# A change to a kernel

A Trainium2 kernel in raw Bass. Each change is traced through the code before it is run; then its result is given, and at the end why.

## The inputs

From the reference program:

~~~python
kernel_name = 'mk_adj_preln_d1_adj_256_747664'
_drawn_inputs = setup_inputs
def setup_inputs(seed: int = 0):
    np.random.seed(seed)
    _w = jnp.asarray
    def _rec_inputs():
        import jax
        import jax.numpy as jnp
        _gk = jax.random.key(seed)
        x = -0.0005207 + 1.001 * jax.random.normal(jax.random.fold_in(_gk, 1), (8192, 256), jnp.float32)
        _a = jax.random.bernoulli(jax.random.fold_in(_gk, 2), 0.00195312, (8192, 8192))
        _a = jnp.logical_or(_a, jnp.swapaxes(_a, -1, -2))
        _a = jnp.logical_or(_a, jnp.eye(8192, dtype=bool))
        adj = _a.astype(jnp.int32)
        return x, adj
    x, adj = _rec_inputs()
    def _L0_gnn_setup():
        import jax, jax.numpy as jnp
        import numpy as np
        N, D, H = (8192, 256, 128)
        NEG_BIG = -1000000000.0
        LEAKY_SLOPE = 0.01
        key = jax.random.key(seed)
        ks = jax.random.split(key, 6)
        inlayer = jax.random.normal(ks[0], (N, D), jnp.float32)
        inlayer2 = jax.random.normal(ks[1], (N, D), jnp.float32)
        adj_mat = jax.random.randint(ks[2], (N, N), 0, 2, jnp.int32)
        W = jax.random.uniform(ks[3], (H, D), jnp.float32, -1.0, 1.0) * np.float32(np.sqrt(6.0 / (D + H)))
        b = jnp.zeros((H,), jnp.float32)
        w1 = jax.random.uniform(ks[4], (H,), jnp.float32, -1.0, 1.0) * np.float32(np.sqrt(6.0 / (H + 1)))
        b1 = jnp.zeros((1,), jnp.float32)
        w2 = jax.random.uniform(ks[5], (H,), jnp.float32, -1.0, 1.0) * np.float32(np.sqrt(6.0 / (H + 1)))
        b2 = jnp.zeros((1,), jnp.float32)
        return {'inlayer': inlayer, 'inlayer2': inlayer2, 'adj_mat': adj_mat, 'W': W, 'b': b, 'w1': w1, 'b1': b1, 'w2': w2, 'b2': b2}
    _L0_gnn_all = _L0_gnn_setup()
    _L0_gnn_in = {k: v for k, v in _L0_gnn_all.items() if k in ('inlayer2', 'W', 'b', 'w1', 'b1', 'w2', 'b2', )}
    del _L0_gnn_all
    return {
        "x": x,
        "adj": adj,
        "L0_gnn_inlayer2": _L0_gnn_in["inlayer2"],
        "L0_gnn_W": _L0_gnn_in["W"],
        "L0_gnn_b": _L0_gnn_in["b"],
        "L0_gnn_w1": _L0_gnn_in["w1"],
        "L0_gnn_b1": _L0_gnn_in["b1"],
        "L0_gnn_w2": _L0_gnn_in["w2"],
        "L0_gnn_b2": _L0_gnn_in["b2"],
    }
def setup_inputs(seed=0):
    import zlib
    import numpy as np
    out = dict(_drawn_inputs(seed))
    spreads = {'L0_gnn_b': (0.0, 0.657)}
    factors = {}
    for name, (base, spread) in spreads.items():
        noise = np.random.default_rng([zlib.crc32(name.encode()), seed]).standard_normal(out[name].shape)
        drawn = base * np.exp(spread * noise) if base else spread * noise
        out[name] = jnp.asarray(drawn.astype(out[name].dtype))
    for name, factor in factors.items():
        out[name] = (out[name] * factor).astype(out[name].dtype)
    return out
~~~

## The kernel

This version passes the check below. Parts that the changes do not touch are left out, as marked.

~~~python
from contextlib import ExitStack
import concourse.bass as bass
from concourse import mybir
ALU = mybir.AluOpType
ACT = mybir.ActivationFunctionType
AX = mybir.AxisListType
F32 = mybir.dt.float32
F16 = mybir.dt.float16
BF16 = mybir.dt.bfloat16
I32 = mybir.dt.int32
P = 128
B = 32
Q = P // B
SLOPE = 0.01
EPS = 1e-5
H_SCALE = 2.0 ** 11
W_SCALE = 2.0 ** 15
M_SCALE = 2.0 ** 17
def graph_attention(nc, x, adj, inlayer2, W, b, w1, b1, w2, b2, out):
    N, D = x.shape
    HID = W.shape[0]
    ROWS = N // P
    CHUNK = 4096
    NCH = N // CHUNK
    CQ = CHUNK // Q
    MC = CQ // B
    TS = 8
    NS = ROWS // TS
    SC = MC // TS
    SQ = TS * B
    DV = D + 1
    DVP = D + 32
    HALF = TS // 2
# ... lines 34 to 40 stand in the diff
    out_rows = out.rearrange("(i p) d -> i p d", p=P)
    x_q = x.rearrange("(c q k t s) d -> c k q s t d", c=NCH, q=Q, k=SC, t=TS)
    in2_q = inlayer2.rearrange("(c q k t s) d -> c k q s t d", c=NCH, q=Q, k=SC, t=TS)
    with ExitStack() as ctx:
        def sb(name, shape, dt):
            return ctx.enter_context(nc.sbuf_tensor(name, shape, dt))
        def sem(name):
            return ctx.enter_context(nc.semaphore(name))
        H = sb("H", [P, ROWS, 2, DVP], F16)
        b_word = sb("b_word", [P, NCH * CQ], F32)
        c_word = sb("c_word", [P, Q * ROWS], F32)
        c_f32 = sb("c_f32", [P, Q * ROWS], F32)
        adj_sb = sb("adj_sb", [P, NCH, Q * CQ], I32)
        mask = sb("mask", [P, NCH, Q * CQ], BF16)
        wgt = sb("wgt", [P, NCH, Q, CQ], F32)
        wT = sb("wT", [P, 4, TS, P], F32)
        x_res = sb("x_res", [P, 2, D], F32)
        o_room = sb("o_room", [P, HALF, D], F32)
        o_raw = o_room[:, 0:2, :]
        o_sb = o_room[:, 2:4, :]
        h_mean = sb("h_mean", [P, D], F32)
# ... lines 62 to 64 left out
        h_f32 = sb("h_f32", [P, HR - 1, HALF, D], F32)
# ... lines 66 to 71 left out
        cst = sb("cst", [P, 2], F32)
        f_col = sb("f_col", [P, ROWS, 2], F32)
        stats = sb("stats", [P, ROWS, 6], F32)
        mv = sb("mv", [P, ROWS, 2], F32)
        tiny = sb("tiny", [P, 8], F32)
        f2_rel = sb("f2_rel", [P, ROWS], F32)
# ... lines 78 to 83 stand in the diff
        minus_half = sb("minus_half", [P, TS], F32)
        rstd = sb("rstd", [P, ROWS], F32)
        D_big = sb("D_big", [P, ROWS], F32)
        D_inv = sb("D_inv", [P, ROWS], F32)
        D_parts = sb("D_parts", [P, ROWS, 2], F16)
        D_inv_parts = sb("D_inv_parts", [P, ROWS, 2], F16)
        h_mul = sb("h_mul", [P, ROWS], F32)
        h_add = sb("h_add", [P, ROWS], F32)
# ... lines 92 to 97 stand in the diff
        cst_ps = small[:, 0, 0:2]
        U_ps = small[:, 1, 0:2 * FM]
        fm_ps = small[0:1, 1, 256:256 + P]
        F_ps = small[:, 1, 384:385]
        hs_ps = small[0:2, 1, 0:D]
        def upper_half(words):
# ... lines 104 to 109 left out
        mask_room = mask[:, 1, :].bitcast(F32)
        f_rows = mask[:, 0, :].bitcast(F32)
        def matrix_room(i):
            return mask_room[:, D + i * P:D + (i + 1) * P]
        W_sb = mask_room[:, 0:D]
# ... lines 115 to 117 left out
        pick = mask_room[:, D + 3 * P:D + (3 + Q) * P].rearrange(
            "p (q i) -> p q i", q=Q)
        def in2_stage(k):
            slot = wgt[:, k // 2, :, :].rearrange("p g n -> p (g n)") if k < 4 else \
                adj_sb[:, (k - 4) // 2, :].bitcast(F32)
            return slot[:, (k % 2) * TS * D:(k % 2 + 1) * TS * D].rearrange("p (t d) -> p t d", d=D)
        def x_stage(k):
            strip_room = H[:, TS * k:TS * (k + 1), :, :].rearrange("p t a d -> p (t a d)").bitcast(F32)
            return strip_room[:, RAW:RAW + TS * D].rearrange("p (t d) -> p t d", d=D)
        def h_slot(n):
            return o_room[:, :, :] if n % HR == HR - 1 else h_f32[:, n % HR, :, :]
# ... lines 129 to 132 left out
        in2T = wT[:, :, :, :].rearrange("p (a e) t i -> p a (e t i)", e=2).rearrange(
            "p a (m n) -> p a m n", m=FM)
        f_cols = wgt[:, 1, 0:2, :].rearrange("p g n -> p (g n)")
        b_f32 = wgt[:, 1, 2:4, :].rearrange("p g n -> p (g n)")
        w_loaded = sem("w_loaded")
# ... lines 138 to 144 stand in the diff
        ones_ready = sem("ones_ready")
        b_rep_ready = sem("b_rep_ready")
        pick_ready = sem("pick_ready")
        w_rep_ready = sem("w_rep_ready")
        u_ps_ready = sem("u_ps_ready")
        cst_ps_ready = sem("cst_ps_ready")
        u_ready = sem("u_ready")
        in2T_ready = sem("in2T_ready")
# ... lines 153 to 160 left out
        f2_rel_ready = sem("f2_rel_ready")
        f_offset_ready = sem("f_offset_ready")
        b_ps_ready = sem("b_ps_ready")
        b_ready = sem("b_ready")
        low_ready = sem("low_ready")
        t_ps_ready = sem("t_ps_ready")
# ... lines 167 to 172 stand in the diff
        square_var_ready = sem("square_var_ready")
        var_ready = sem("var_ready")
        rstd_ready = sem("rstd_ready")
        h_affine_ready = sem("h_affine_ready")
# ... lines 177 to 187 stand in the diff
        mm_done = sem("mm_done")
        x_loaded = [sem(f"x_loaded{i}") for i in range(2)]
        fin_step = sem("fin_step")
        scaled = sem("scaled")
        pool_step = sem("pool_step")
# ... lines 193 to 195 left out
        def row_tiles(eng, body, ahead=0):
            body(0, 0, 0)
            for v in range(ahead):
                body(2 * v + 1, 1, v)
                body(2 * v + 2, 0, v + 1)
            with eng.Fori(ahead, ROWS // 2 - 1) as v:
                body(2 * v + 1, 1, v)
                body(2 * v + 2, 0, v + 1)
            body(ROWS - 1, 1, ROWS // 2 - 1)
        def is_row(I, n):
            return type(I) is int and I == n
        block = ctx.enter_context(nc.Block())
# ... lines 208 to 247 stand in the diff
                        sp.dma_start(x_res[:, par, :], x_rows[I]).then_inc(x_loaded[par], 16)
            row_tiles(sp, body, ahead=1)
            for i in range(2):
                sp.wait_ge(o_ready, ROWS - 1 + i)
                sp.dma_start(out_rows[ROWS - 2 + i], o_sb[:, i, :]).then_inc(o_stored[i], 16)
            for i in range(2):
                sp.wait_ge(o_stored[i], 16 * ROWS // 2)
        @block.gpsimd
        def _(pool):
            nc.gpsimd.memset(ident[:, :], 0.0).then_inc(zeroed, 1)
            nc.gpsimd.memset(minus_half[:, :], -0.5).then_inc(zeroed, 1)
# ... lines 259 to 287 stand in the diff
                pool.wait_ge(o_stored[par], 16 * half)
                pool.wait_ge(scaled, I + 1)
                pool.wait_ge(x_loaded[par], 16 * half + 16)
                nc.gpsimd.tensor_tensor(x_res[:, par, :], o_raw[:, par, :], x_res[:, par, :],
                                        ALU.add).then_inc(pool_step, 1)
                nc.gpsimd.tensor_scalar(o_sb[:, par, :], h_mean[:, :], no_nb[:, par:par + 1], None,
                                        ALU.mult).then_inc(pool_step, 1)
# ... lines 295 to 309 stand in the diff
        def _(act):
# ... lines 311 to 317 stand in the diff
            def b_of_chunk(c):
                act.wait_ge(b_ps_ready, c + 1)
                nc.scalar.activation(b_f32[:, c * CQ:(c + 1) * CQ], rp[:, c, :], ACT.Exp, scale=1.0 - SLOPE,
                                     bias=tiny[:, 3:4]).then_inc(b_ready, 1)
# ... lines 322 to 331 stand in the diff
                if not is_row(I, 0):
                    act.wait_ge(o_ready, I - 1)
                nc.scalar.activation(o_raw[:, par, :], acc[:, par, 0:D], ACT.Copy,
                                     scale=r_den[:, par:par + 1]).then_inc(scaled, 1)
            def values(n):
                act.wait_ge(h_affine_ready, n // 2 + 1)
# ... lines 338 to 400 stand in the diff
                        for g in range(Q):
                            mask_part(I, g, c)
                    scale_rows(I - 2, par, half - 1)
            row_tiles(act, body, ahead=1)
            for i in range(2):
                scale_rows(ROWS - 2 + i, i, ROWS // 2 - 1)
        @block.vector
        def _(dve):
            steps = [0]
            def then_wait(ins):
                steps[0] += 1
                ins.then_inc(dve_step, 1)
                dve.wait_ge(dve_step, steps[0])
            nc.vector.memset(ones[:, :], 1.0).then_inc(ones_ready, 1)
            then_wait(nc.vector.memset(quads[:, :], 0.0))
# ... lines 416 to 422 left out
            nc.vector.tensor_scalar(b_rep[:, :], ones[:, :], b_col[:, 0:1], None, ALU.mult).then_inc(b_rep_ready, 1)
            def turn_in2(k):
                dve.wait_ge(in2_loaded[k], 64)
                if k >= 2:
                    dve.wait_ge(f_done, k - 1)
                for e in range(2):
                    nc.vector.transpose(in2T[:, k % 2, :, :].rearrange("p m (t s) -> p t m s", t=TS)[
                                            :, HALF * e:HALF * (e + 1), :, :],
                                        in2_stage(k)[:, HALF * e:HALF * (e + 1), :]).then_inc(in2T_ready, 1)
            turn_in2(0)
            dve.wait_ge(u_ps_ready, 1)
            for a in range(Q):
                nc.vector.tensor_scalar(V[:, :, B * a:B * (a + 1)].rearrange("p m (o v) -> p m o v", o=2),
                                        U_ps.rearrange("p (m o) -> p m o", m=FM).unsqueeze(3)
                                        .broadcast_to([P, FM, 2, B // 2]),
                                        quads[:, B * a:B * a + 1], None, ALU.mult).then_inc(u_ready, 1)
            dve.wait_ge(cst_ps_ready, 1)
            nc.vector.tensor_copy(cst[:, :], cst_ps).then_inc(u_ready, 1)
# ... lines 441 to 446 left out
            nc.vector.tensor_reduce(same[:, :], ident[:, :].rearrange("p (q s) -> p s q", q=Q), AX.X,
                                    ALU.add).then_inc(pick_ready, 1)
            dve.wait_ge(pick_ready, Q + 1)
            nc.vector.tensor_scalar(f2_of[:, :], quads[:, :], same[:, B // 2:B // 2 + 1], None,
                                    ALU.mult).then_inc(f2_of_ready, 1)
            def chunk_f(c):
                at = slice(c * ROWS // NCH, (c + 1) * ROWS // NCH)
                dve.wait_ge(f_rows_ready, c + 1)
                dve.wait_ge(in2T_ready, 2 * SC)
                then_wait(nc.vector.transpose(f_cols[:, c * CQ:(c + 1) * CQ], f_rows[:, c * CQ:(c + 1) * CQ]))
                then_wait(nc.vector.tensor_copy(f_col[:, at, :], f_cols[:, c * CQ:(c + 1) * CQ].rearrange(
                    "p (j o v) -> p j o v", o=2, v=B // 2)[:, :, :, 0]))
                then_wait(nc.vector.reduce_max(tiny[:, 6 + c:7 + c], f_col[:, at, 1], AX.X))
                if c == 1:
                    nc.vector.tensor_tensor(tiny[:, 0:1], tiny[:, 6:7], tiny[:, 7:8], ALU.max).then_inc(f_max_part, 1)
# ... lines 462 to 469 stand in the diff
                dve.wait_ge(stats_ready, TS * (k - AS + 1))
                for j in range(TS * k, TS * (k + 1)):
                    ins = nc.vector.bn_aggr(out=mv[:, j, :], in_=stats[:, j, :])
                then_wait(ins)
# ... lines 474 to 514 stand in the diff
                                                      in1=upper_half(words), op0=ALU.mult, op1=ALU.subtract)
            def pack_b(c):
                dve.wait_ge(b_ready, c + 1)
# ... lines 518 to 527 stand in the diff
                if not (is_row(I, 0) and k < 4):
                    dve.wait_ge(mm_done, 8 * I + (k - 3) if k >= 3 else 8 * I - (3 - k))
                nc.vector.transpose(wT[:, k % 4, :, :].rearrange("p t (g r) -> p g t r", g=Q),
                                    wgt[:, c, :, s * SQ:(s + 1) * SQ]).then_inc(t_ready, 1)
            def finish_0(I, par, half):
                dve.wait_ge(mm_done, 8 * I + 8)
                if not is_row(I, 0):
                    dve.wait_ge(o_ready, I - 1)
                nc.vector.tensor_scalar(no_nb[:, par:par + 1], acc[:, par, D:DV], 0.0, None,
                                        ALU.is_equal).then_inc(fin_step, 1)
            def finish_1(I, par, half):
                dve.wait_ge(fin_step, 3 * I + 1)
                nc.vector.tensor_tensor(den[:, par:par + 1], acc[:, par, D:DV], no_nb[:, par:par + 1],
                                        ALU.add).then_inc(fin_step, 1)
# ... lines 542 to 574 stand in the diff
                    elif not is_row(I, ROWS - 1):
                        weights(I + 1, g, 0)
                for u in range(NS):
# ... lines 578 to 585 stand in the diff
                        if u == 4:
                            finish_previous(finish_2)
                    else:
                        next_weights(g, c)
# ... lines 590 to 607 stand in the diff
                                                ALU.mult).then_inc(h_sum_ready, 1)
                    if is_row(I, 1) and u == 2:
                        dve.wait_ge(h_mean_ps_ready, 1)
                        nc.vector.tensor_copy(h_mean[:, :], hm_ps).then_inc(h_mean_done, 1)
            row_tiles(dve, body, ahead=1)
            for step in (finish_0, finish_1, finish_2):
                step(ROWS - 1, 1, ROWS // 2 - 1)
        @block.tensor
        def _(pe):
# ... lines 617 to 626 left out
            def f_of_strip(k):
                pe.wait_ge(in2T_ready, 2 * (k + 1))
                for m in range(FM):
                    mm = pe.matmul(rp[:, k // SC, SQ * (k % SC):SQ * (k % SC + 1)], V[:, m, :], in2T[:, k % 2, m, :],
                                   start=(m == 0), stop=(m == FM - 1))
                mm.then_inc(f_done, 1)
            def b_exponents(c):
                pe.wait_ge(f_rows_ready, c + 1)
                for n in range(2):
                    mm = pe.matmul(rp[:, c, n * 512:(n + 1) * 512], f2_of[:, :],
                                   f_rows[:, c * CQ + n * 512:c * CQ + (n + 1) * 512], start=True, stop=True)
                mm.then_inc(b_ps_ready, 1)
            pe.wait_ge(u_ready, Q)
            for k in range(NS):
# ... lines 641 to 653 stand in the diff
                mm = pe.matmul(t_ps[:, ROWS * q:ROWS * (q + 1)], pick[:, q, :], low[:, :], start=True, stop=True)
            mm.then_inc(t_ps_ready, 1)
            def products(I, par, k):
                pe.wait_ge(t_ready, 8 * I + (k + 1))
                for t in range(TS):
                    j = TS * k + t
                    for part in range(2):
                        pe.matmul(acc[:, par, 0:DV], w_hi[:, k % 4, t, :], H[:, j, part, 0:DV],
                                  start=(j == 0 and part == 0), stop=False)
                    mm = pe.matmul(acc[:, par, 0:DV], w_lo[:, k % 4, t, :], H[:, j, 0, 0:DV],
# ... lines 664 to 669 stand in the diff
                                       start=(j == 0 and part == 0), stop=(j == ROWS - 1 and part == 1))
                return mm
            def body(I, par, half):
                for k in range(NS):
# ... lines 674 to 681 stand in the diff
                if is_row(I, 0):
                    mm.then_inc(h_sum_done, 1)
                    pe.wait_ge(h_sum_ready, 1)
                    pe.matmul(hm_ps, ones[0:2, :], h_sum[:, :], start=True, stop=True).then_inc(h_mean_ps_ready, 1)
            row_tiles(pe, body)
# ... lines 687 to 701 left out
~~~

## The check

Each version is built for the chip and then run in the instruction-level simulator with its race detector on. The run must end, and the outputs must be finite and agree with the reference within bounds. A version can fail by a data race, a semaphore race, a deadlock, NaN or inf, wrong values, a read of memory that it has not written, or a refusal by the build. The simulator fills memory that was never written with NaN and refuses most reads of bytes that still belong to an earlier tile.

## Change 1, to the kernel above

~~~diff
--- before.py
+++ after.py
@@ -34,7 +34,7 @@
     HR = 4
     RAW = (TS * 2 * DVP - TS * 2 * D) // 2
     FM = D // B
-    AS = 3
+    AS = 2
     assert HID == P and HALF == Q and D == 2 * P and NCH == 2 and SC == Q == 4 and NS == 8
     adj_q = adj.rearrange("(i g r) (c q n) -> i c q r g n", g=Q, r=B, q=Q, n=CQ)
     x_rows = x.rearrange("(i p) d -> i p d", p=P)
@@ -78,6 +78,8 @@
         t_row = sb("t_row", [P, ROWS], F32)
         low = sb("low", [P, ROWS], F32)
         var_eps = sb("var_eps", [P, ROWS], F32)
+        neg_mul = sb("neg_mul", [P, ROWS], F32)
+        D_neg = sb("D_neg", [P, ROWS], F32)
         x_sum = sb("x_sum", [P, AS * TS], F32)
         neg_mean = sb("neg_mean", [P, AS * TS], F32)
         square_sum = sb("square_sum", [P, AS * TS], F32)
@@ -92,6 +94,8 @@
         h_sum = sb("h_sum", [2, D], F32)
         rp = ctx.enter_context(nc.psum_tensor("rp", [P, 2, CQ], F32))
         acc = ctx.enter_context(nc.psum_tensor("acc", [P, 2, 512], F32))
+        acc_room = acc[:, :, :].rearrange("p a n -> p (a n)")
+        row0_mask = [[rp[:, 0, :], rp[:, 1, :], acc_room, rp[:, 0, :]], [rp[:, 1, :], rp[:, 0, :], rp[:, 1, :], rp[:, 0, :]]]
         small = ctx.enter_context(nc.psum_tensor("small", [P, 2, 512], F32))
         t_ps = small[:, 0, :]
         hm_ps = small[:, 0, 0:D]
@@ -138,7 +142,6 @@
         biases_loaded = sem("biases_loaded")
         in2_loaded = [sem(f"in2_loaded{i}") for i in range(NS)]
         xs_loaded = [sem(f"xs_loaded{i}") for i in range(NS)]
-        xs_far_loaded = [sem(f"xs_far_loaded{i}") for i in range(NS)]
         zeroed = sem("zeroed")
         ident_ready = sem("ident_ready")
         quads_ready = sem("quads_ready")
@@ -167,6 +170,10 @@
         c_exp = sem("c_exp")
         packed = sem("packed")
         D_exp = sem("D_exp")
+        D_scaled = sem("D_scaled")
+        affine_step = sem("affine_step")
+        neg_mul_ready = sem("neg_mul_ready")
+        D_parts_ready = sem("D_parts_ready")
         stats_ready = sem("stats_ready")
         x_passes = sem("x_passes")
         neg_mean_ready = sem("neg_mean_ready")
@@ -177,11 +184,13 @@
         h_ready = sem("h_ready")
         hi_ready = sem("hi_ready")
         lo_ready = sem("lo_ready")
+        hi_act_ready = sem("hi_act_ready")
+        lo_dve_ready = sem("lo_dve_ready")
+        D_column_ready = sem("D_column_ready")
         h_sum_done = sem("h_sum_done")
         h_sum_ready = sem("h_sum_ready")
         h_mean_ps_ready = sem("h_mean_ps_ready")
         adj_loaded = [sem(f"adj_loaded{c}") for c in range(NCH)]
-        adj_far_loaded = [sem(f"adj_far_loaded{c}") for c in range(NCH)]
         m_ready = sem("m_ready")
         p_ready = sem("p_ready")
         t_ready = sem("t_ready")
@@ -208,40 +217,42 @@
         def load_strip(eng, stage, source, k, signal, quadrants):
             for q in quadrants:
                 eng.dma_start(stage[B * q:B * (q + 1), :, :], source[k // SC, k % SC, q]).then_inc(signal, 16)
-        def load_adj(eng, I, c, signal, quadrants=(0, 2, 1, 3)):
+        def load_adj(eng, I, c, quadrants=(0, 2, 1, 3)):
             for q in quadrants:
                 eng.dma_start(adj_sb[B * q:B * (q + 1), c, :].rearrange("r (g n) -> r g n", g=Q),
-                              adj_q[I, c, q]).then_inc(signal, 16)
+                              adj_q[I, c, q]).then_inc(adj_loaded[c], 16)
         def load_in2(eng, first, end, quadrants):
             for k in range(first, end):
                 load_strip(eng, in2_stage(k), in2_q, k, in2_loaded[k], quadrants)
-        def load_x(eng, first, end, signals, quadrants):
+        def load_x(eng, first, end, quadrants):
             for k in range(first, end):
-                load_strip(eng, x_stage(k), x_q, k, signals[k], quadrants)
+                load_strip(eng, x_stage(k), x_q, k, xs_loaded[k], quadrants)
+        def first_loads(eng, quadrants):
+            load_in2(eng, 0, 4, quadrants)
+            load_x(eng, 0, 1, quadrants)
+            load_in2(eng, 4, 6, quadrants)
+            load_x(eng, 1, 2, quadrants)
+            load_in2(eng, 6, 8, quadrants)
+            load_x(eng, 2, 4, quadrants)
+        def first_adj(eng, c, quadrants):
+            eng.wait_ge(in2T_ready, 2 * (6 + 2 * c))
+            load_adj(eng, 0, c, quadrants)
         @block.sync
         def _(sp):
             sp.dma_start(W_sb[:, :], W).then_inc(w_loaded, 16)
             sp.dma_start(w12[:, 0:1], w1.rearrange("(h o) -> h o", o=1)).then_inc(w_loaded, 16)
             sp.dma_start(w12[:, 1:2], w2.rearrange("(h o) -> h o", o=1)).then_inc(w_loaded, 16)
-            load_in2(sp, 0, 4, (0, 1))
-            load_x(sp, 0, 1, xs_loaded, (0, 1))
-            load_in2(sp, 4, 5, (0, 1))
-            load_x(sp, 1, 2, xs_loaded, (0, 1))
-            load_in2(sp, 5, 8, (0, 1))
-            load_x(sp, 2, 4, xs_loaded, (0, 1))
-            sp.wait_ge(in2T_ready, 2 * 6)
-            load_adj(sp, 0, 0, adj_loaded[0], (0, 1))
-            load_x(sp, 4, 6, xs_loaded, (0, 1))
-            sp.wait_ge(in2T_ready, 2 * 8)
-            load_adj(sp, 0, 1, adj_loaded[1], (0, 1))
-            load_x(sp, 6, 8, xs_loaded, (0, 1))
+            first_loads(sp, (0, 1))
+            first_adj(sp, 0, (0, 1))
+            load_x(sp, 4, 8, (0, 1))
+            first_adj(sp, 1, (0, 1))
             for i in range(2):
                 sp.dma_start(x_res[:, i, :], x_rows[i]).then_inc(x_loaded[i], 16)
             def body(I, par, half):
                 for n in range(NS):
                     if n % Q == Q - 1 and not is_row(I, ROWS - 1):
                         sp.wait_ge(m_ready, 8 * I + (n + 1))
-                        load_adj(sp, I + 1, n // Q, adj_loaded[n // Q])
+                        load_adj(sp, I + 1, n // Q)
                     if n == NS - 1 and not (is_row(I, 0) or is_row(I, 1)):
                         sp.wait_ge(o_ready, I - 1)
                         sp.dma_start(out_rows[I - 2], o_sb[:, par, :]).then_inc(o_stored[par], 16)
@@ -259,29 +270,45 @@
             pool.wait_ge(zeroed, 2)
             nc.gpsimd.affine_select(out=ident[:, :], in_=ident[:, :], compare_op=ALU.not_equal, fill=1.0, base=0,
                                     pattern=[[-1, P]], channel_multiplier=1).then_inc(ident_ready, 1)
-            for k, ahead in ((0, 2), (1, 3), (2, 6), (3, 7)):
-                pool.wait_ge(in2_loaded[ahead], 64)
-                load_x(pool, k, k + 1, xs_far_loaded, (2, 3))
-            pool.wait_ge(in2T_ready, 2 * 6)
-            load_adj(pool, 0, 0, adj_far_loaded[0], (2, 3))
-            load_x(pool, 4, 6, xs_far_loaded, (2, 3))
-            pool.wait_ge(in2T_ready, 2 * 8)
-            load_adj(pool, 0, 1, adj_far_loaded[1], (2, 3))
-            load_x(pool, 6, 8, xs_far_loaded, (2, 3))
-            def variance_of_squares(k):
-                pool.wait_ge(x_passes, 2 * TS * (k + 1))
-                nc.gpsimd.tensor_scalar(var_eps[:, TS * k:TS * (k + 1)], square_sum[:, TS * k:TS * (k + 1)], 1.0 / D,
-                                        EPS, ALU.mult, ALU.add).then_inc(square_var_ready, 1)
+            rstd_order = (0, 2, 3, 1, 4, 5, 6, 7)
             def rstds(k):
+                at = slice(TS * k, TS * (k + 1))
                 if k < AS:
+                    pool.wait_ge(x_passes, TS * (AS + k + 1))
+                    nc.gpsimd.tensor_scalar(var_eps[:, at], square_sum[:, at], 1.0 / D, EPS, ALU.mult,
+                                            ALU.add).then_inc(square_var_ready, 1)
                     pool.wait_ge(square_var_ready, k + 1)
                 else:
                     pool.wait_ge(var_ready, k - AS + 1)
-                nc.gpsimd.tensor_tensor(rstd[:, TS * k:TS * (k + 1)], var_eps[:, TS * k:TS * (k + 1)],
-                                        minus_half[:, :], ALU.pow).then_inc(rstd_ready, 1)
+                nc.gpsimd.tensor_tensor(rstd[:, at], var_eps[:, at], minus_half[:, :], ALU.pow).then_inc(rstd_ready, 1)
+            def scale_D():
+                pool.wait_ge(D_exp, 1)
+                nc.gpsimd.tensor_scalar(D_neg[:, :], D_big[:, :], -H_SCALE, None, ALU.mult).then_inc(D_scaled, 1)
+                pool.wait_ge(D_scaled, 1)
+                nc.gpsimd.tensor_scalar(D_big[:, :], D_big[:, :], H_SCALE, None, ALU.mult).then_inc(D_scaled, 1)
+                pool.wait_ge(D_scaled, 2)
+            def affine(k):
+                at = slice(TS * k, TS * (k + 1))
+                pool.wait_ge(rstd_ready, rstd_order.index(k) + 1)
+                nc.gpsimd.tensor_tensor(h_mul[:, at], rstd[:, at], D_big[:, at], ALU.mult).then_inc(affine_step, 1)
+                if k < AS:
+                    pool.wait_ge(neg_mean_ready, k + 1)
+                    pool.wait_ge(affine_step, 2 * k + 1)
+                    nc.gpsimd.tensor_tensor(h_add[:, at], neg_mean[:, at], h_mul[:, at],
+                                            ALU.mult).then_inc(affine_step, 1)
+                else:
+                    nc.gpsimd.tensor_tensor(neg_mul[:, at], rstd[:, at], D_neg[:, at], ALU.mult).then_inc(neg_mul_ready, 1)
+                    pool.wait_ge(neg_mul_ready, k - AS + 1)
+                    nc.gpsimd.tensor_tensor(h_add[:, at], mv[:, at, 0], neg_mul[:, at],
+                                            ALU.mult).then_inc(affine_step, 1)
+            def D_column(k):
+                pool.wait_ge(h_ready, TS * (k + 1))
+                pool.wait_ge(D_parts_ready, 1)
+                nc.gpsimd.tensor_copy(H[:, TS * k:TS * (k + 1), :, D],
+                                      D_parts[:, TS * k:TS * (k + 1), :]).then_inc(D_column_ready, 1)
             def low_of_values(n):
                 pool.wait_ge(h_ready, HALF * (n + 1))
-                pool.wait_ge(hi_ready, n + 1)
+                pool.wait_ge(hi_ready, n // 2 + 1)
                 nc.gpsimd.tensor_tensor(H[:, HALF * n:HALF * (n + 1), 1, 0:D], h_slot(n),
                                         H[:, HALF * n:HALF * (n + 1), 0, 0:D], ALU.subtract).then_inc(lo_ready, 1)
             def finish(I, par, half):
@@ -295,15 +322,21 @@
                 pool.wait_ge(pool_step, 2 * I + 2)
                 nc.gpsimd.tensor_tensor(o_sb[:, par, :], o_sb[:, par, :], x_res[:, par, :],
                                         ALU.add).then_inc(o_ready, 1)
-            for k in range(AS):
-                variance_of_squares(k)
+            for k in (0, 2, 3, 1):
                 rstds(k)
-            rstds(3)
-            for k in range(NS):
+            scale_D()
+            for k in range(4):
+                affine(k)
+            low_of_values(0)
+            rstds(4)
+            affine(4)
+            D_column(0)
+            for k in range(1, NS):
                 low_of_values(2 * k)
-                if k < 4:
+                if k + 4 < NS:
                     rstds(k + 4)
-                low_of_values(2 * k + 1)
+                    affine(k + 4)
+                D_column(k)
             pool.wait_ge(h_mean_done, 1)
             row_tiles(pool, finish, ahead=1)
         @block.scalar
@@ -311,7 +344,7 @@
             act.dma_start(b_col[:, :], b.rearrange("(h o) -> h o", o=1)).then_inc(biases_loaded, 16)
             act.dma_start(b12[:, 0:1], b1.rearrange("(h o) -> h o", o=1)).then_inc(biases_loaded, 16)
             act.dma_start(b12[:, 1:2], b2.rearrange("(h o) -> h o", o=1)).then_inc(biases_loaded, 16)
-            load_in2(act, 0, 8, (2, 3))
+            first_loads(act, (2, 3))
             def f_to_sbuf(c):
                 act.wait_ge(f_done, SC * (c + 1))
                 nc.scalar.copy(f_rows[:, c * CQ:(c + 1) * CQ], rp[:, c, :]).then_inc(f_rows_ready, 1)
@@ -322,10 +355,11 @@
             def mask_part(I, g, c):
                 if not is_row(I, 0):
                     act.wait_ge(p_ready, 8 * I + (Q * c + g - 7))
-                if is_row(I, 0):
-                    act.wait_ge(adj_far_loaded[c], 32)
-                act.wait_ge(adj_loaded[c], 16 * Q * I + 32)
-                nc.scalar.activation(mask[:, c, g * CQ:(g + 1) * CQ], adj_sb[:, c, g * CQ:(g + 1) * CQ], ACT.Relu,
+                if is_row(I, 0) and Q * c + g >= 3:
+                    act.wait_ge(p_ready, (1, 2, 4, 5, 6)[Q * c + g - 3])
+                act.wait_ge(adj_loaded[c], 16 * Q * (I + 1))
+                place = row0_mask[c][g] if is_row(I, 0) else mask[:, c, g * CQ:(g + 1) * CQ]
+                nc.scalar.activation(place, adj_sb[:, c, g * CQ:(g + 1) * CQ], ACT.Relu,
                                      scale=M_SCALE).then_inc(m_ready, 1)
             def scale_rows(I, par, half):
                 act.wait_ge(fin_step, 3 * I + 3)
@@ -338,63 +372,93 @@
                 if n == HR - 1:
                     act.wait_ge(x_passes, 2 * TS * AS)
                 if n >= HR:
-                    act.wait_ge(hi_ready, n - HR + 1)
-                    act.wait_ge(lo_ready, n - HR + 1)
+                    m = n - HR
+                    act.wait_ge(hi_act_ready if m % 2 else hi_ready, m // 2 + 1)
+                    act.wait_ge(lo_dve_ready if m % 2 else lo_ready, m // 2 + 1)
                 for t in range(HALF):
                     j = HALF * n + t
                     nc.scalar.activation(h_slot(n)[:, t, :], x_stage(n // 2)[:, j % TS, :], ACT.Relu,
                                          scale=h_mul[:, j:j + 1], bias=h_add[:, j:j + 1]).then_inc(h_ready, 1)
-            def x_pass(n, func, accum, **kw):
+            def high_of_values(n):
+                act.wait_ge(h_ready, HALF * (n + 1))
+                nc.scalar.copy(H[:, HALF * n:HALF * (n + 1), 0, 0:D], h_slot(n)).then_inc(hi_act_ready, 1)
+            def x_pass(n, k, func, accum, **kw):
                 if n >= HALF:
                     act.wait_ge(x_passes, n - HALF + 1)
-                k, j = n // (2 * TS), n % TS
-                nc.scalar.activation(o_room[:, n % HALF, :], x_stage(k)[:, j, :], func,
-                                     accum_out=accum[:, TS * k + j:TS * k + j + 1], **kw).then_inc(x_passes, 1)
+                t = n % TS
+                nc.scalar.activation(o_room[:, n % HALF, :], x_stage(k)[:, t, :], func,
+                                     accum_out=accum[:, TS * k + t:TS * k + t + 1], **kw).then_inc(x_passes, 1)
             def sums(k):
-                act.wait_ge(xs_loaded[k], 32)
-                act.wait_ge(xs_far_loaded[k], 32)
-                for n in range(2 * TS * k, 2 * TS * k + TS):
-                    x_pass(n, ACT.Copy, x_sum)
-                act.wait_ge(x_passes, 2 * TS * k + TS)
+                act.wait_ge(xs_loaded[k], 64)
+                for t in range(TS):
+                    x_pass(TS * k + t, k, ACT.Copy, x_sum)
+                act.wait_ge(x_passes, TS * (k + 1))
                 nc.scalar.mul(neg_mean[:, TS * k:TS * (k + 1)], x_sum[:, TS * k:TS * (k + 1)],
                               -1.0 / D).then_inc(neg_mean_ready, 1)
             def squares(k):
                 act.wait_ge(neg_mean_ready, k + 1)
-                for n in range(2 * TS * k + TS, 2 * TS * (k + 1)):
-                    x_pass(n, ACT.Square, square_sum, bias=neg_mean[:, TS * k + n % TS:TS * k + n % TS + 1])
+                for t in range(TS):
+                    x_pass(TS * (AS + k) + t, k, ACT.Square, square_sum, bias=neg_mean[:, TS * k + t:TS * k + t + 1])
             sums(0)
+            sums(1)
+            f_to_sbuf(0)
+            first_adj(act, 0, (2, 3))
+            load_x(act, 4, 5, (2, 3))
             squares(0)
-            f_to_sbuf(0)
-            sums(1)
+            f_to_sbuf(1)
+            load_x(act, 5, 6, (2, 3))
             squares(1)
-            sums(2)
-            f_to_sbuf(1)
-            squares(2)
-            act.wait_ge(f_offset_ready, 1)
-            b_of_chunk(0)
+            load_x(act, 6, 8, (2, 3))
             act.wait_ge(f2_rel_ready, 1)
             nc.scalar.activation(D_big[:, :], f2_rel[:, :], ACT.Exp, scale=SLOPE).then_inc(D_exp, 1)
             nc.scalar.activation(D_inv[:, :], f2_rel[:, :], ACT.Exp, scale=-SLOPE).then_inc(D_exp, 1)
+            act.wait_ge(f_offset_ready, 1)
+            b_of_chunk(0)
             b_of_chunk(1)
+            first_adj(act, 1, (2, 3))
             act.wait_ge(t_ps_ready, 1)
             nc.scalar.activation(c_f32[:, :].rearrange("p (c q m) -> p q c m", c=NCH, q=Q),
                                  t_ps[:, 0:Q * ROWS].rearrange("p (q c m) -> p q c m", q=Q, c=NCH),
                                  ACT.Exp).then_inc(c_exp, 1)
+            values(0)
             mask_part(0, 0, 0)
+            values(1)
             mask_part(0, 1, 0)
-            values(0)
+            high_of_values(1)
             mask_part(0, 2, 0)
+            values(2)
             mask_part(0, 3, 0)
-            values(1)
-            for u in range(NS):
-                if u + 1 < NS:
-                    values(2 * u + 2)
-                if u == 0:
-                    act.wait_ge(packed, 1)
-                for m in ((4,), (5, 6), (7, 8), (9,), (10, 11), (12, 13), (14,), (15,))[u]:
-                    mask_part(m // NS, m % Q, m % NS // Q)
-                if u + 1 < NS:
-                    values(2 * u + 3)
+            mask_part(0, 0, 1)
+            values(3)
+            values(4)
+            high_of_values(3)
+            mask_part(0, 1, 1)
+            values(5)
+            values(6)
+            high_of_values(5)
+            values(7)
+            values(8)
+            high_of_values(7)
+            values(9)
+            mask_part(0, 2, 1)
+            high_of_values(9)
+            mask_part(0, 3, 1)
+            values(10)
+            values(11)
+            values(12)
+            high_of_values(11)
+            values(13)
+            mask_part(1, 0, 0)
+            high_of_values(13)
+            values(14)
+            values(15)
+            mask_part(1, 1, 0)
+            high_of_values(15)
+            mask_part(1, 2, 0)
+            mask_part(1, 3, 0)
+            act.wait_ge(packed, 1)
+            for g in range(Q):
+                mask_part(1, g, 1)
             def body(I, par, half):
                 if not (is_row(I, 0) or is_row(I, 1)):
                     for c in range(NCH):
@@ -462,8 +526,7 @@
             def raw_stats(first, end):
                 for j in range(first, end):
                     if j == first or j % TS == 0:
-                        dve.wait_ge(xs_loaded[j // TS], 32)
-                        dve.wait_ge(xs_far_loaded[j // TS], 32)
+                        dve.wait_ge(xs_loaded[j // TS], 64)
                     nc.vector.bn_stats(out=stats[:, j, :], in_=x_stage(j // TS)[:, j % TS, :]).then_inc(stats_ready, 1)
             def mean_var(k):
                 at = slice(TS * k, TS * (k + 1))
@@ -474,41 +537,38 @@
                 nc.vector.tensor_scalar(var_eps[:, at], mv[:, at, 1], EPS, None, ALU.add).then_inc(var_ready, 1)
             for k in range(2, NS):
                 turn_in2(k)
+            raw_stats(16, 28)
+            mean_var(2)
             chunk_f(0)
-            raw_stats(24, 32)
+            raw_stats(28, 31)
+            chunk_f(1)
+            raw_stats(31, 32)
             mean_var(3)
-            chunk_f(1)
-            raw_stats(32, 33)
+            dve.wait_ge(u_ready, Q + 1)
+            then_wait(nc.vector.tensor_tensor(tiny[:, 4:5], cst[:, 0:1], cst[:, 1:2], ALU.add))
             dve.wait_ge(fm_ps_ready, 1)
             nc.vector.reduce_max(tiny[0:1, 1:2], fm_ps, AX.X).then_inc(f_max_ready, 1)
-            dve.wait_ge(u_ready, Q + 1)
-            then_wait(nc.vector.tensor_tensor(tiny[:, 4:5], cst[:, 0:1], cst[:, 1:2], ALU.add))
-            raw_stats(33, 34)
+            raw_stats(32, 34)
             dve.wait_ge(F_ps_ready, 1)
+            then_wait(nc.vector.tensor_copy(tiny[:, 2:3], F_ps))
+            nc.vector.tensor_scalar(f2_rel[:, :], f_col[:, :, 1], tiny[:, 2:3], None,
+                                    ALU.subtract).then_inc(f2_rel_ready, 1)
             nc.vector.tensor_scalar(tiny[:, 3:4], F_ps, SLOPE - 1.0, None, ALU.mult).then_inc(f_offset_ready, 1)
-            then_wait(nc.vector.tensor_copy(tiny[:, 2:3], F_ps))
             then_wait(nc.vector.tensor_tensor(tiny[:, 5:6], tiny[:, 4:5], tiny[:, 2:3], ALU.add))
             then_wait(nc.vector.tensor_scalar(t_row[:, :], f_col[:, :, 0], tiny[:, 5:6], 1.0 - SLOPE, ALU.add, ALU.mult))
             nc.vector.tensor_scalar(low[:, :], t_row[:, :], -1.0, 0.0, ALU.mult, ALU.min).then_inc(low_ready, 1)
-            nc.vector.tensor_scalar(f2_rel[:, :], f_col[:, :, 1], tiny[:, 2:3], None,
-                                    ALU.subtract).then_inc(f2_rel_ready, 1)
-            def affine(k):
-                at = slice(TS * k, TS * (k + 1))
-                dve.wait_ge(rstd_ready, k + 1)
-                then_wait(nc.vector.tensor_tensor(h_mul[:, at], rstd[:, at], D_big[:, at], ALU.mult))
-                if k < AS:
-                    nc.vector.tensor_tensor(h_add[:, at], neg_mean[:, at], h_mul[:, at],
-                                            ALU.mult).then_inc(h_affine_ready, 1)
-                else:
-                    nc.vector.scalar_tensor_tensor(out=h_add[:, at], in0=mv[:, at, 0], scalar=-1.0, in1=h_mul[:, at],
-                                                   op0=ALU.mult, op1=ALU.mult).then_inc(h_affine_ready, 1)
+            raw_stats(34, 40)
+            mean_var(4)
+            raw_stats(40, 44)
             def high_of_values(n):
+                dve.wait_ge(h_ready, HALF * (n + 1))
+                nc.vector.tensor_copy(H[:, HALF * n:HALF * (n + 1), 0, 0:D], h_slot(n)).then_inc(hi_ready, 1)
+            def low_of_values(n):
                 at = slice(HALF * n, HALF * (n + 1))
                 dve.wait_ge(h_ready, HALF * (n + 1))
-                if n % 2 == 1:
-                    nc.vector.tensor_copy(H[:, HALF * (n - 1):HALF * (n + 1), :, D],
-                                          D_parts[:, HALF * (n - 1):HALF * (n + 1), :])
-                nc.vector.tensor_copy(H[:, at, 0, 0:D], h_slot(n)).then_inc(hi_ready, 1)
+                dve.wait_ge(hi_act_ready, n // 2 + 1)
+                nc.vector.tensor_tensor(H[:, at, 1, 0:D], h_slot(n), H[:, at, 0, 0:D],
+                                        ALU.subtract).then_inc(lo_dve_ready, 1)
             def pack(words, values):
                 then_wait(nc.vector.tensor_scalar(upper_half(words), upper_half(values), W_SCALE, None, ALU.mult))
                 return nc.vector.scalar_tensor_tensor(out=lower_half(words), in0=values, scalar=W_SCALE,
@@ -518,10 +578,10 @@
                 return pack(b_word[:, c * CQ:(c + 1) * CQ], b_f32[:, c * CQ:(c + 1) * CQ])
             def weights(I, g, c):
                 dve.wait_ge(m_ready, 8 * I + (Q * c + g + 1))
+                shown = row0_mask[c][g] if is_row(I, 0) else mask[:, c, g * CQ:(g + 1) * CQ]
                 nc.vector.scalar_tensor_tensor(out=wgt[:, c, g, :], in0=b_word[:, c * CQ:(c + 1) * CQ],
                                                scalar=c_word[:, bass.ds(Q * I + g, 1)],
-                                               in1=mask[:, c, g * CQ:(g + 1) * CQ], op0=ALU.max,
-                                               op1=ALU.min).then_inc(p_ready, 1)
+                                               in1=shown, op0=ALU.max, op1=ALU.min).then_inc(p_ready, 1)
             def turn(I, k):
                 c, s = divmod(k, SC)
                 dve.wait_ge(p_ready, 8 * I + Q * (c + 1))
@@ -542,33 +602,66 @@
             def finish_2(I, par, half):
                 dve.wait_ge(fin_step, 3 * I + 2)
                 nc.vector.reciprocal(r_den[:, par:par + 1], den[:, par:par + 1]).then_inc(fin_step, 1)
-            raw_stats(34, 38)
-            dve.wait_ge(D_exp, 2)
-            then_wait(nc.vector.tensor_scalar(D_big[:, :], D_big[:, :], H_SCALE, None, ALU.mult))
-            affine(0)
             then_wait(pack_b(0))
-            affine(1)
             dve.wait_ge(c_exp, 1)
             then_wait(pack(c_word[:, :], c_f32[:, :]))
-            nc.vector.tensor_copy(D_parts[:, :, 0], D_big[:, :])
+            pack_b(1).then_inc(packed, 1)
+            high_of_values(0)
+            weights(0, 0, 0)
+            raw_stats(44, 48)
+            mean_var(5)
+            weights(0, 1, 0)
+            weights(0, 2, 0)
+            high_of_values(2)
+            dve.wait_ge(D_scaled, 2)
+            then_wait(nc.vector.tensor_copy(D_parts[:, :, 0], D_big[:, :]))
             then_wait(nc.vector.tensor_copy(D_inv_parts[:, :, 0], D_inv[:, :]))
-            nc.vector.tensor_tensor(D_parts[:, :, 1], D_big[:, :], D_parts[:, :, 0], ALU.subtract)
-            then_wait(nc.vector.tensor_tensor(D_inv_parts[:, :, 1], D_inv[:, :], D_inv_parts[:, :, 0], ALU.subtract))
-            weights(0, 0, 0)
-            raw_stats(38, 40)
-            mean_var(4)
-            weights(0, 1, 0)
-            high_of_values(0)
-            weights(0, 2, 0)
-            high_of_values(1)
+            nc.vector.tensor_tensor(D_parts[:, :, 1], D_big[:, :], D_parts[:, :, 0], ALU.subtract).then_inc(D_parts_ready, 1)
+            nc.vector.tensor_tensor(D_inv_parts[:, :, 1], D_inv[:, :], D_inv_parts[:, :, 0],
+                                    ALU.subtract).then_inc(D_parts_ready, 1)
+            low_of_values(1)
             weights(0, 3, 0)
-            pack_b(1).then_inc(packed, 1)
-            affine(2)
-            affine(3)
+            raw_stats(48, 52)
+            turn(0, 0)
+            weights(0, 0, 1)
+            high_of_values(4)
+            low_of_values(3)
+            raw_stats(52, 56)
+            mean_var(6)
+            raw_stats(56, 60)
+            turn(0, 1)
+            high_of_values(6)
+            low_of_values(5)
+            raw_stats(60, 64)
+            mean_var(7)
+            turn(0, 2)
+            weights(0, 1, 1)
+            high_of_values(8)
+            low_of_values(7)
+            turn(0, 3)
+            weights(0, 2, 1)
+            low_of_values(9)
+            high_of_values(10)
+            weights(0, 3, 1)
+            turn(0, 4)
+            high_of_values(12)
+            low_of_values(11)
+            turn(0, 5)
+            turn(0, 6)
+            low_of_values(13)
+            high_of_values(14)
+            dve.wait_ge(t_ready, 4)
+            weights(1, 0, 0)
+            turn(0, 7)
+            low_of_values(15)
+            weights(1, 1, 0)
+            weights(1, 2, 0)
+            weights(1, 3, 0)
             def body(I, par, half):
+                if is_row(I, 0):
+                    return
                 def finish_previous(step):
-                    if not is_row(I, 0):
-                        step(I - 1, 1 - par, half - 1 + par)
+                    step(I - 1, 1 - par, half - 1 + par)
                 def next_weights(g, c):
                     if c == 0:
                         weights(I, g, 1)
@@ -578,8 +671,7 @@
                     c, g = divmod(u, Q)
                     if g == 0:
                         turn(I, u)
-                        if not is_row(I, 0) or c == 1:
-                            dve.wait_ge(t_ready, 8 * I + u)
+                        dve.wait_ge(t_ready, 8 * I + u)
                         if u == 4:
                             finish_previous(finish_1)
                         next_weights(g, c)
@@ -590,18 +682,6 @@
                         turn(I, u)
                         if u == 3:
                             finish_previous(finish_0)
-                    if is_row(I, 0):
-                        if u + 1 < NS:
-                            high_of_values(2 * u + 2)
-                        if u < 3:
-                            raw_stats(TS * (u + 5), TS * (u + 5) + HALF)
-                        if u + 1 < NS:
-                            high_of_values(2 * u + 3)
-                        if u < 3:
-                            raw_stats(TS * (u + 5) + HALF, TS * (u + 6))
-                            mean_var(u + 5)
-                        if u < 4:
-                            affine(u + 4)
                     if is_row(I, 1) and u == 1:
                         dve.wait_ge(h_sum_done, 1)
                         nc.vector.tensor_scalar(h_sum[:, :], hs_ps, 1.0 / (H_SCALE * N), None,
@@ -641,13 +721,13 @@
                 f_of_strip(k)
             pe.wait_ge(f2_of_ready, 1)
             b_exponents(0)
-            b_exponents(1)
             pe.wait_ge(ident_ready, 1)
             pe.wait_ge(f_max_part, 1)
             pe.wait_ge(u_ready, Q + 1)
             pe.transpose(fm_ps, tiny[:, 0:1], ident[:, :]).then_inc(fm_ps_ready, 1)
             pe.wait_ge(f_max_ready, 1)
             pe.matmul(F_ps, ones[0:1, :], tiny[0:1, 1:2], start=True, stop=True).then_inc(F_ps_ready, 1)
+            b_exponents(1)
             pe.wait_ge(low_ready, 1)
             pe.wait_ge(pick_ready, Q + 1)
             for q in range(Q):
@@ -664,6 +744,7 @@
                                    start=False, stop=(j == ROWS - 1))
                 mm.then_inc(mm_done, 1)
             def sum_of_values(k):
+                pe.wait_ge(D_parts_ready, 2)
                 for j in range(TS * k, TS * (k + 1)):
                     for part in range(2):
                         mm = pe.matmul(hs_ps, D_inv_parts[:, j, :], H[:, j, part, 0:D],
@@ -674,8 +755,8 @@
                     if k == NS - 1:
                         pe.wait_ge(scaled, I)
                     if is_row(I, 0):
-                        pe.wait_ge(hi_ready, 2 * k + 2)
-                        pe.wait_ge(lo_ready, 2 * k + 2)
+                        for part in (hi_ready, hi_act_ready, lo_ready, lo_dve_ready, D_column_ready):
+                            pe.wait_ge(part, k + 1)
                     products(I, par, k)
                     if is_row(I, 0):
                         mm = sum_of_values(k)
~~~

### Trace

1. The hunks, in order.
- `AS` 3 to 2: sizes of `x_sum`, `neg_mean`, `square_sum`, and strip split.
- New SBUF `neg_mul`, `D_neg`, 64 F32 each.
- `acc_room` and `row0_mask`: row 0 masks go to the PSUM tensors `rp` and `acc`.
- `xs_far_loaded` and `adj_far_loaded` are removed; new `D_scaled`, `affine_step`, `neg_mul_ready`, `D_parts_ready`, `hi_act_ready`, `lo_dve_ready`, `D_column_ready`.
- Loads: quadrants 2, 3 move from the gpsimd queue to the scalar queue.
- Pool: `rstds` reordered, new `scale_D`, `affine`, `D_column`; it lows only even halves.
- Scalar: `mask_part` waits and place, `values` slot waits, new `high_of_values`, `x_pass` numbering, new prologue.
- Vector: statistics start at row 16, `affine` removed, even highs and odd lows, row 0 unrolled, early `weights(1, ., 0)`.
- Tensor: `b_exponents(1)` later, new waits in row 0.

2. Sizes. `neg_mul` and `D_neg` add 512 bytes per partition; three arrays shrink by 8 words, 96 bytes. Net growth is 416 bytes, small. `x_sum` of 16 columns is indexed by `TS * k + t`, at most 15. Closed.

3. Loads. `xs_loaded[k]` gets 2 quadrants from sp and 2 from act, 64, and both waits ask for 64. `adj_loaded[c]` gets 64 for row 0; `16 * Q * (I + 1)` is 64 for row 0 and 128 for row 1. Row 1's load follows `m_ready` 4 or 8, which is past the row 0 wait, so no mixture of increments meets 64. The adjacency for chunk 0 replaces in2 stages 4 and 5 after `in2T_ready` 12; chunk 1 replaces stages 6 and 7 after 16. Can act's `first_adj(act, 0, ...)` block the turn it waits for? `turn_in2(5)` needs `f_done` 4 and its strip, already queued by `first_loads`; PE needs nothing from act for it but the bias loads, which act issues first. Closed.

4. Passes over x. `sums(0)` and `sums(1)` are n = 0 to 15, `squares(0)` 16 to 23, `squares(1)` 24 to 31. Pool waits `TS * (AS + k + 1)`: 24 for k = 0, 32 for k = 1. `values(3)` waits `2 * TS * AS` = 32 before taking `o_room`. The counts agree.

5. Statistics. `raw_stats(16, 28)` gives 12 increments and `mean_var(2)` wants `TS * (k - AS + 1)` = 8. After row 31 the count is 16, what `mean_var(3)` wants; `mean_var(7)` wants 48 after row 63, which is 48. `rstds(2)` wants `var_ready` 1 and `rstds(3)` wants 2. `rstd_order.index(k) + 1` gives 1, 4, 2, 3 for k = 0, 1, 2, 3, the issue order. Closed.

6. Pool `scale_D`: `D_exp` 1 is the `D_big` exponential. `D_neg` is written, `D_scaled` 1 awaited, then `D_big` is scaled in place and 2 awaited. Vector reads `D_inv` behind `D_scaled` 2 with no `D_exp` 2 wait; it has passed `c_exp` 1, which a later scalar instruction raises. The Trainium skill's ScalarE queue is strict FIFO (TensorE page), so the `D_inv` write precedes that increment. Closed.

7. Row 0 masks. `row0_mask` in m order is rp0, rp1, acc, rp0, rp1, rp0, rp1, rp0. The waits for m = 3 to 7 are `(1, 2, 4, 5, 6)`: m = 3 overwrites m = 0 (p 1), m = 4 overwrites m = 1 (p 2), m = 5 overwrites m = 3 (p 4), m = 6 overwrites m = 4 (p 5), m = 7 overwrites m = 5 (p 6). All cover the reader. The writes are F32, the 4-byte dtype the Trainium skill's PSUM page demands, and the vector instruction has one PSUM tensor input. The accumulation into `acc` follows `t_ready` 1, behind `turn(0, 0)` and `p_ready` 4, past the acc mask's reader at 3. `mask_part(0, 0, 0)` overwrites rp0 after act's own `b_of_chunk(0)` read it, and PE's last write there is behind `b_ps_ready`. Closed.

8. Pool `affine(k)`. `h_mul` raises `affine_step` to 1 for k = 0, the wait is `2 * k + 1` = 1, and `h_add` makes it 2. For k = 1: 3, wait 3, 4. For k = 2: 5, then `neg_mul_ready` 1 awaited, `h_add` 6. Internally this is ordered. Who learns of it on the scalar engine?

9. The consumer is `values(n)`. Its first line, outside every changed hunk, stays `act.wait_ge(h_affine_ready, n // 2 + 1)`. The increments of `h_affine_ready` in the earlier version were the two branches of vector's `affine`: `ALU.mult).then_inc(h_affine_ready, 1)` and `op0=ALU.mult, op1=ALU.mult).then_inc(h_affine_ready, 1)`. Both are removed in the hunk that drops `def affine(k)` from vector. The pool replacement raises `affine_step` and `neg_mul_ready` only. No added line names `h_affine_ready`.

10. Could an unprinted line raise it? The unprinted ranges are unchanged. The printed affine calls supplied eight increments, one per strip, exactly what `values(15)` needs. An unseen surplus increment would have let the earlier version's `values` pass a strip early. The printed text offers no other source.

11. Consequence. Scalar runs `c_exp`, then `values(0)` waits for `h_affine_ready` 1 with the value at 0. `mask_part(0, 0, 0)` is behind it, so `m_ready` stays 0. Vector finishes `pack_b(1)` and stops in `high_of_values(0)` at `h_ready` 4. Pool finishes `affine(3)` and stops in `low_of_values(0)` at the same semaphore. PE stops at `t_ready` 1 in `products(0, 0, 0)`. Sp stops at `m_ready` 4. Every engine is held.

12. Remaining places. The slot waits in `values` split by parity: n = 5 reuses slot 1 and needs `hi_act_ready` 1 and `lo_dve_ready` 1; n = 4 needs `hi_ready` 1 and `lo_ready` 1. These match. The H strip overlays `x_stage`: an even half covers words 0 to 1151, which meets tokens 0 to 3 only, all read by `h_ready` `HALF * (n + 1)`. PE in row 0 waits `k + 1` on five semaphores, one increment per strip each. None of these is passed.

13. Weighing. Nothing before `values(0)` shows an unordered access: the loads, statistics, exponentials and pool affine all have their waits. The missing producer of `h_affine_ready` is certain on every schedule and comes before the first mask. The forecast is a deadlock, with the scalar engine waiting on a semaphore that nothing raises.

Verdict before the run: it deadlocks (chance of passing: 3 in 100).

### Result

The version deadlocked.

~~~text
DeadlockException: Deadlock detected!
simulate(): machine quiescent with 29 timeline(s) still parked — deadlock:
  core 0 I-1111: parked on SemWait { wait: SyncWait { sync_type: semaphore, id: 157, ant_name: Some("h_ready"), wait_mode: sem_ge_imm, wait_value: Some(4), wait_reg: None }, receive_overhead_ns: 7 }
  core 0 I-1781: parked on SemWait { wait: SyncWait { sync_type: semaphore, id: 158, ant_name: Some("hi_ready"), wait_mode: sem_ge_imm, wait_value: Some(1), wait_reg: None }, receive_overhead_ns: 12 }
  core 0 I-318: parked on SemWait { wait: SyncWait { sync_type: semaphore, id: 157, ant_name: Some("h_ready"), wait_mode: sem_ge_imm, wait_value: Some(4), wait_reg: None }, receive_overhead_ns: 8 }
[cut]
~~~

## Trying a fix

Steps 9 to 11 found it. The message's `h_ready` 4 waits match vector's `high_of_values(0)` and gpsimd's `low_of_values(0)`, and `hi_ready` 1 matches the tensor engine or gpsimd; the cut hides scalar's wait. `values` must follow `affine_step`, which gpsimd already raises twice per strip.

~~~diff
--- before.py
+++ after.py
@@ -369,5 +369,5 @@
                                      scale=r_den[:, par:par + 1]).then_inc(scaled, 1)
             def values(n):
-                act.wait_ge(h_affine_ready, n // 2 + 1)
+                act.wait_ge(affine_step, 2 * (n // 2) + 2)
                 if n == HR - 1:
                     act.wait_ge(x_passes, 2 * TS * AS)
~~~

Strip k of gpsimd's `affine` brings `affine_step` to 2k + 2 after both `h_mul` and `h_add`, so each half waits for its own strip, and `values(15)` asks for 16, the final count. Only gpsimd raises the semaphore, in its program order. The row 0 interleaving traced onwards finds slot, mask and strip waits satisfiable. The remaining risk is a race in that long prologue, which the deadlock kept from running. Chance of passing: 85 in 100.

The patched version failed with a data race.

~~~text
RaceCondition: Single-core race (core 0)
WRITE(rp) without proper synchronization with prior op READ(rp) which is Activation instruction #76, but this WRITE is only synchronized with Activation instructions through #74.
Prior Instruction I-586 : ACT Activation wait:S[b_ps_ready]>=1 out=[dt.float32@wgt_set+6144:[[8192, 128], [1, 1024]]] in=[dt.float32@rp_set:[[2048, 128], [1, 1024]], dt.float32@tiny_set+3:[[8, 128], [1, 1]], 0.99, 0] func=ActivationFunctionType.Exp  update:S[b_ready]++1
Current Instruction I-600 : ACT Activation wait:S[adj_loaded0]>=64 out=[dt.float32@rp_set:[[2048, 128], [1, 1024]]] in=[dt.int32@adj_sb_set:[[8192, 128], [1, 1024]], 0, 131072, 0] func=ActivationFunctionType.Relu  update:S[m_ready]++1
~~~

### A second try, on top of the first

The first deadlock is gone; the race it hid now shows. In the message, current I-600 is `mask_part(0, 0, 0)`, a Relu write to `rp` behind `adj_loaded0` 64. Prior I-586, Activation #76, is `b_of_chunk(0)`, which reads the same 1024 words behind `b_ps_ready` 1 and raises `b_ready`. Scalar's waits before the mask cover its own work only through #74: likely the `D_big` exponential, known through `D_exp`, gpsimd and `affine_step`. Queue order does not satisfy the detector. The change's `row0_mask` placement sets this off. `mask_part(0, 1, 0)` has the same slip with `rp[:, 1, :]` and `b_of_chunk(1)`. Scalar must wait for `b_ready` 2 before its first mask. Later masks in `rp` sit behind `p_ready`, which follows both `pack_b` calls, so one wait before the first mask suffices.

~~~diff
--- before.py
+++ after.py
@@ -422,4 +422,5 @@
                                  ACT.Exp).then_inc(c_exp, 1)
             values(0)
+            act.wait_ge(b_ready, 2)
             mask_part(0, 0, 0)
             values(1)
~~~

Both exponentials raise `b_ready` once, are issued before the wait and depend on nothing behind it, so 2 is reached without a deadlock and orders both reads of `rp` before the masks. `pack_b` still reads its own counts. Slot reuse, `H` over `x_stage` and early `weights(1, ., 0)` all have waits directly or through another engine. What remains is an unseen user of `acc` or `mask` in left-out lines. Chance of passing: 82 in 100.

The patched version passed the check.

The first wait alone ended the stall at `values(0)`, since the race was reported at a mask behind it; the last run shows that both waits together pass the check. Neither version was run on a chip. The patch cures both faults and keeps the whole change. Try 2's "must wait for `b_ready` 2 before its first mask" is too strong: that mask needs count 1, the second needs 2. In try 1, "or gpsimd" is wrong: gpsimd stands at `h_ready` first. `h_affine_ready` remains declared without a printed use.

## Why change 1 failed

Rule, from the code: a `wait_ge` for a count above 0 passes only when enough increments bring its semaphore to that count. Before the change, the two branches of vector's `affine` raised `h_affine_ready` once per strip. No printed line of the failing version raises it, so `values(0)` never starts. The patched wait needs both gpsimd increments of the strip, so it covers `h_mul` and `h_add`, the `scale` and `bias` of `values`.

The second rule comes from the race message: a write over words that an earlier compute instruction of the same engine read needs a wait that covers that read, directly or through another engine, or an explicit drain between the two. Before the change the row 0 masks went to the SBUF tensor `mask`, so no mask wrote over the `rp` words that `b_of_chunk` reads. `row0_mask` took that separation away, and the wait on `b_ready` supplies the order.

A chip would hang at the first fault too: the Trainium skill's page on debugging hangs names an unsatisfiable semaphore wait as a cause.

The trace in hindsight. Steps 9 to 11 decided the hang: the wait stayed and both increments went. Step 11 is false at "PE stops at `t_ready` 1 in `products(0, 0, 0)`": the row 0 loop waits for `hi_ready` 1 first. Step 7 closed the rp0 overwrite on "act's own `b_of_chunk(0)`", queue order alone; once the hang was mended, the check flagged exactly that pair. The step also left out the second pair of the same kind, `mask_part(0, 1, 0)` over the words of `rp[:, 1, :]` that `b_of_chunk(1)` reads. Step 8's "Internally this is ordered" holds for what each instruction reads, since for k = 2 `h_add` reads `neg_mul` and not `h_mul`; the patched version passes with those lines unchanged. Step 10 leaned on left-out lines, by inference from the passing kernel.

To carry over. When a producer moves to another engine and its semaphore is replaced, search for every remaining wait on the old name, and make the final increment cover each buffer that the waiter reads. When a result moves to reused memory, see that a wait before the overwrite covers the last reader, directly or through another engine, even when reader and writer are on the same engine.
